# Layer norm, causal linear attention gated by a top-two expert network

A Trainium2 kernel in raw Bass, and a series of changes to it. Each change is traced through the code, then its result is given.

The kernel normalises 16 chunks of 128 tokens, runs causal attention with exponential features over groups of four heads, and routes tokens through top-two experts beside a shared expert. Each engine runs its own program, built around some of these: `group_0` for the first head group, `over_tiles` for the expert tiles in rings of three, and `other_groups` for the remaining head groups. `step` works ahead, projecting slot n + 5 and making features for slot n + 4, with two alternating positions in `stack_hi`, `stack_lo` and `squares`. The eight PSUM banks are shared between attention and the expert tiles. Only semaphores order the engines, and each wait names an absolute count, often computed from the group, step or tile index.

## The inputs

The reference program's inputs, by name, type and shape:

~~~text
L0_attn_x: float32 [1, 2048, 128]
L0_attn_Wq: float32 [128, 1024]
L0_attn_Wk: float32 [128, 1024]
L0_attn_Wv: float32 [128, 1024]
L0_attn_Wo: float32 [1024, 128]
L0_attn_W_feat: float32 [64, 128]
L0_ffn_Wr1: float32 [128, 32]
L0_ffn_br1: float32 [32]
L0_ffn_Wr2: float32 [32, 8]
L0_ffn_br2: float32 [8]
L0_ffn_Ws1: float32 [128, 512]
L0_ffn_bs1: float32 [512]
L0_ffn_Ws2: float32 [512, 128]
L0_ffn_bs2: float32 [128]
L0_ffn_We1: float32 [8, 128, 512]
L0_ffn_be1: float32 [8, 512]
L0_ffn_We2: float32 [8, 512, 128]
L0_ffn_be2: float32 [8, 128]
~~~

## The kernel

This version passes the check below. Parts that the changes do not touch are left out, as marked.

~~~python
from contextlib import ExitStack
import concourse.bass as bass
import concourse.mybir as mybir
F32 = mybir.dt.float32
F32R = mybir.dt.float32r
U32 = mybir.dt.uint32
I32 = mybir.dt.int32
ALU = mybir.AluOpType
ACT = mybir.ActivationFunctionType
AX = mybir.AxisListType
P = 128
HD = 64
NF = 128
HG = 4
NCHUNK = 16
UNIT = 4
TU = UNIT * P
EV = HD + 1
LN_EPS = 1e-5
EPS = 1e-6
def build(nc, x, Wq, Wk, Wv, Wo, W_feat, Wr1, br1, Wr2, br2, Ws1, bs1, Ws2, bs2, We1, be1, We2, be2, out):
    T, C = x.shape[1], x.shape[2]
    H = Wq.shape[1] // HD
    NG = H // HG
    GW = HG * HD
    NU = NCHUNK // UNIT
    R = Wr1.shape[1]
    E, _, I = We1.shape
    IB = I // P
    TOP = 2
    TILES = TOP * NCHUNK + E - 1
    SHIFT = P.bit_length() - 1
    RING = 3
# ... lines 34 to 36 left out
    x_slots = nc.dram_tensor("x_slots", (TILES * P, C), F32, kind="Internal").ap()
    y_slots = nc.dram_tensor("y_slots", (TILES * P, C), F32, kind="Internal").ap()
    with ExitStack() as ctx:
        def sb(name, shape, dt=F32):
            return ctx.enter_context(nc.sbuf_tensor(name, shape, dt))
        def sem(name):
            return ctx.enter_context(nc.semaphore(name))
# ... lines 44 to 116 left out
        EARLY = E + 1 - 4 * TU // I
# ... lines 118 to 128 left out
        bank = [ctx.enter_context(nc.psum_tensor(f"bank{i}", [P, 512], F32)) for i in range(8)]
        PROJ, VY, FEAT, SCORE, KTOK, OUT, STATE = bank[0], bank[1], bank[2:4], bank[4], bank[5], bank[6], bank[7]
# ... lines 131 to 133 left out
        r_in, b_in, e2_in, bd_in, e1b_in = sem("r_in"), sem("b_in"), sem("e2_in"), sem("bd_in"), sem("e1b_in")
        e1_in = [sem("e1_in0"), sem("e1_in1")]
        out_done = sem("out_done")
        consts_done = sem("consts_done")
        bd_zero = sem("bd_zero")
        half_done = sem("half_done")
        var_done, eps_done, pow_done, rstd_done = sem("var_done"), sem("eps_done"), sem("pow_done"), sem("rstd_done")
        r_split = sem("r_split")
        w_hi_done = [sem("wq_hi_done"), sem("wk_hi_done"), sem("wv_hi_done")]
        w_split = [sem("wq_split"), sem("wk_split"), sem("wv_split")]
        hi_done = sem("hi_done")
        e1_split, late_split = sem("e1_split"), sem("late_split")
        xn_done, xn_half_done = sem("xn_done"), sem("xn_half_done")
        xt_ready, xhi_done, xlo_done = sem("xt_ready"), sem("xhi_done"), sem("xlo_done")
        dve = sem("dve")
        rh_ready, rh_done, lg_ready = sem("rh_ready"), sem("rh_done"), sem("lg_ready")
        lg_done, ex_done, d_done, e2x_done = sem("lg_done"), sem("ex_done"), sem("d_done"), sem("e2x_done")
        w_done, wt_ready, wt_done = sem("w_done"), sem("wt_ready"), sem("wt_done")
        wf_high, wf_split = sem("wf_high"), sem("wf_split")
        proj_ready = sem("proj_ready")
        q_high, q_low, squared, sq_high = sem("q_high"), sem("q_low"), sem("squared"), sem("sq_high")
        sq_low = [sem("sq0_low"), sem("sq1_low")]
        feat_ready, phi_done = sem("feat_ready"), sem("phi_done")
        score_ready, masked = sem("score_ready"), sem("masked")
        ktok_ready, ktok_done = sem("ktok_ready"), sem("ktok_done")
        outp_ready, y_done = sem("outp_ready"), sem("y_done")
        vy_ready, v_done, yt_ready, yt_done = sem("vy_ready"), sem("v_done"), sem("yt_ready"), sem("yt_done")
# ... lines 161 to 169 left out
        l1_ready, l1_biased, l1_done = sem("l1_ready"), sem("l1_biased"), sem("l1_done")
        ht_ready, ht_done = sem("ht_ready"), sem("ht_done")
        l2_ready, l2_done = sem("l2_ready"), sem("l2_done")
        stored = [sem(f"stored{i}") for i in range(RING)]
        gathered, combined = [sem(f"gathered{i}") for i in range(4)], sem("combined")
        g_done, m_done, res_done = sem("g_done"), sem("m_done"), sem("res_done")
        block = ctx.enter_context(nc.Block())
        FEAT_AHEAD, PROJ_AHEAD = 4, 5
        KEPT = NCHUNK + FEAT_AHEAD
        def group_0(step, after, between):
            for i in range(-PROJ_AHEAD, NCHUNK):
                step(0, i, (0, KEPT))
                between(i)
            after(0)
        def slot_kept(step):
            step(1, -1, (KEPT, NG * NCHUNK))
        def other_groups(eng, step, after, between, first_chunk):
            slots = (KEPT, NG * NCHUNK)
            first_chunk()
            with eng.Fori(1, NG - 1) as g:
                for i in range(NCHUNK):
                    step(g, i, slots)
                after(g)
            for i in range(NCHUNK):
                step(NG - 1, i, slots)
                between(i)
            after(NG - 1)
        def proj_bank(i):
            return SCORE if i < 0 and (i + PROJ_AHEAD) % 2 else PROJ
        def ahead(g, i, by, slots):
            return not isinstance(g, int) or slots[0] <= g * NCHUNK + i + by < slots[1]
        HEADS = ((slice(0, HD), 0), (slice(HD, P), 1))
        def nothing(i):
            pass
        L1_AHEAD, X_AHEAD, LOAD_AHEAD = 2, RING, 2 * RING
        assert TILES > 2 * LOAD_AHEAD
        def over_tiles(eng, turn, shared_end, attention_start):
            for s in range(-LOAD_AHEAD, RING):
                turn(s, s % RING, s // RING)
                if s == -L1_AHEAD:
                    shared_end()
            with eng.Fori(1, (TILES - LOAD_AHEAD) // RING) as r:
                for k in range(RING):
                    turn(r * RING + k, k, r)
            for s in range(TILES - LOAD_AHEAD, TILES):
                turn(s, s % RING, s // RING)
                if s == TILES - 1 - L1_AHEAD:
                    attention_start()
        def within(s, by):
            return not isinstance(s, int) or 0 <= s + by < TILES
        RESPLIT = {9: (0, 14), 11: (1, 16), 12: (2, 16)}
        GATHERS = {i: (i // 3 * 4 + 2, i // 3 * 4 + 3) if i % 3 == 2 else (i // 3 * 4 + i % 3,) for i in range(NCHUNK // 4 * 3)}
        GATE_STEP = 13
        FINISHES = (4, 8, 12, 15, 16)
        ROUTER = {-5: (0, 1), -4: (2, 3)}
        LOGITS = {-3: (0, 1), -2: (2,), -1: (3,)}
        RANK_STEP = 5
        WEIGHTS_STEP = NCHUNK - 2
        ZERO_DMAS = -(-TILES // NCHUNK)
        @block.sync
        def _(sp):
            for u in range(NU):
                sp.dma_start(x_sb[:, u * UNIT:(u + 1) * UNIT, :], x_d[:, u * UNIT:(u + 1) * UNIT, :]).then_inc(x_in[u], 16)
            for j, (src, arrived) in enumerate(((Wq, w_in[0]), (Wk, w_in[1]), (Wv, w_in[2]))):
                sp.dma_start(w_raw[:, j, :], src[:, 0:GW]).then_inc(arrived, 16)
            sp.wait_ge(bd_zero, 1)
            sp.dma_start(wr1[:, 0:R], Wr1).then_inc(r_in, 16)
            sp.dma_start(br1_c[:, :], br1.rearrange("(r a) -> r a", a=1)).then_inc(r_in, 16)
            sp.dma_start(wr2[0:R, :], Wr2).then_inc(r_in, 16)
            sp.dma_start(wr2[R:R + 1, :], br2.rearrange("(a e) -> a e", a=1)).then_inc(r_in, 16)
            sp.dma_start(wf_raw[0:HD, 0, :], W_feat).then_inc(wf_in, 16)
            sp.dma_start(wf_raw[HD:P, 1, :], W_feat).then_inc(wf_in, 16)
            sp.dma_start(wo[:, :, :], Wo.rearrange("(b p) c -> p b c", p=P)).then_inc(wo_in, 16)
            for j, src in enumerate((Wq, Wk, Wv)):
                sp.wait_ge(w_split[j], 1)
                sp.dma_start(w_raw[:, j, :], src[:, GW:2 * GW]).then_inc(w_in[j], 16)
            def first_layer(e):
                if e >= EARLY + 2:
                    sp.wait_ge(late_split, e - 1 - EARLY)
                elif e >= 2:
                    sp.wait_ge(e1_split, e - 1)
                sp.dma_start(e1_raw[:, e % 2, :], Ws1 if e == 0 else We1[e - 1]).then_inc(e1_in[e % 2], 16)
# ... lines 252 to 273 left out
            for u in range(NU):
                sp.wait_ge(scattered[u], 16 * TOP * UNIT)
            x_by_tile = x_slots.rearrange("(n p) c -> p n c", p=P)
            y_by_tile = y_slots.rearrange("(n p) c -> p n c", p=P)
            def turn(s, k, r):
                if within(s, LOAD_AHEAD):
                    if not isinstance(s, int) or s >= -X_AHEAD:
                        sp.wait_ge(t_ready, s + (X_AHEAD + 1))
                    sp.dma_start(x_ring[:, k, :], x_by_tile[:, bass.ds(s + LOAD_AHEAD, 1), :]).then_inc(tile_in[k], 16)
                if within(s, 0):
                    sp.wait_ge(l2_done, s + 1)
                    sp.dma_start(y_by_tile[:, bass.ds(s, 1), :], y_ring[:, k, :]).then_inc(stored[k], 16)
            over_tiles(sp, turn, lambda: None, lambda: None)
            with sp.Fori(1, NG - 1) as g:
                for j, src in enumerate((Wq, Wk, Wv)):
                    sp.wait_ge(w_split[j], g + 1)
                    sp.dma_start(w_raw[:, j, :], src[:, bass.ds((g + 1) * GW, GW)]).then_inc(w_in[j], 16)
            for j, (first, upto) in enumerate(zip((0,) + FINISHES, FINISHES)):
                sp.wait_ge(res_done, j + 1)
                sp.dma_start(out_d[:, first:upto, :], x_sb[:, first:upto, :]).then_inc(out_done, 16)
            sp.wait_ge(out_done, 16 * len(FINISHES))
        @block.gpsimd
        def _(pool):
            nc.gpsimd.memset(ident[:, :], 0.0).then_inc(consts_done, 1)
            pool.wait_ge(consts_done, 1)
            nc.gpsimd.affine_select(out=ident[:, :], in_=ident[:, :], compare_op=ALU.not_equal, fill=1.0, base=0,
                                    pattern=[[-1, P]], channel_multiplier=1).then_inc(consts_done, 1)
            nc.gpsimd.memset(minus_half[:, :], -0.5)
            nc.gpsimd.memset(s1_rows[:, :], 0.0)
            nc.gpsimd.memset(wr1[:, :], 0.0).then_inc(bd_zero, 1)
            nc.gpsimd.memset(ones[:, :], 1.0)
            nc.gpsimd.memset(before[:, :], 1.0)
            nc.gpsimd.iota(iota_t[:, :, :], pattern=[[1, TILES], [0, E - 1]], base=0, channel_multiplier=0,
                           allow_small_or_imprecise_dtypes=True)
            nc.gpsimd.iota(iota_e[:, :, :], pattern=[[0, NCHUNK], [1, E]], base=0, channel_multiplier=0,
                           allow_small_or_imprecise_dtypes=True)
            nc.gpsimd.memset(causal[:, :], 1.0).then_inc(consts_done, 1)
            pool.wait_ge(consts_done, 3)
            nc.gpsimd.affine_select(out=causal[:, :], in_=causal[:, :], compare_op=ALU.is_ge, fill=0.0, base=0,
                                    pattern=[[1, P]], channel_multiplier=-1)
            for u in range(NU):
                part = slice(u * UNIT, (u + 1) * UNIT)
                pool.wait_ge(var_done, u + 1)
                nc.gpsimd.tensor_scalar(rstd[:, part], mean_var[:, part, 1], LN_EPS, None, ALU.add).then_inc(eps_done, 1)
                pool.wait_ge(eps_done, u + 1)
                nc.gpsimd.tensor_tensor(rstd[:, part], rstd[:, part], minus_half[:, part], ALU.pow).then_inc(pow_done, 1)
            nc.gpsimd.affine_select(out=before[:, :], in_=before[:, :], compare_op=ALU.is_gt, fill=0.0, base=0,
                                    pattern=[[1, P]], channel_multiplier=-1).then_inc(consts_done, 1)
            splits = [0]
            def split(hi, lo, raw):
                nc.gpsimd.tensor_copy(hi, raw).then_inc(hi_done, 1)
                splits[0] += 1
                pool.wait_ge(hi_done, splits[0])
                return nc.gpsimd.tensor_tensor(lo, raw, hi.bitcast(F32), ALU.subtract)
            pool.wait_ge(r_in, 64)
            split(wr1_hi, wr1_lo, wr1[:, :]).then_inc(r_split, 1)
            nc.gpsimd.memset(v1[:, :, :, :, HD:EV], 1.0).then_inc(consts_done, 1)
            pool.wait_ge(r_split, 1)
            pool.wait_ge(consts_done, 5)
            def step(g, i, slots):
                if ahead(g, i, PROJ_AHEAD, slots):
                    s = (i + PROJ_AHEAD) % 2
                    slot_end = g * NCHUNK + (i + PROJ_AHEAD + 1)
                    def low(rows, h):
                        return nc.gpsimd.tensor_tensor(stack_lo[rows, s, h, :], squares[rows, s, :],
                                                       stack_hi[rows, s, h, :].bitcast(F32), ALU.subtract)
                    if not isinstance(slot_end, int) or slot_end > 1:
                        pool.wait_ge(sq_low[0], slot_end - 1)
                        pool.wait_ge(sq_low[1], slot_end - 1)
                    pool.wait_ge(sq_high, slot_end * 2 - 1)
                    low(slice(HD, P), 0).then_inc(sq_low[0], 1)
                    if i >= 0:
                        pool.wait_ge(sq_low[0], slot_end)
                        pool.wait_ge(sq_high, slot_end * 2)
                        low(slice(0, HD), 1).then_inc(sq_low[1], 1)
            def scatter(k, n):
                nc.gpsimd.indirect_dma_start(x_slots, bass.IndirectOffsetOnAxis(ap=slot[:, k, n:n + 1], axis=0),
                                             xn[:, n, :], None).then_inc(scattered[n // UNIT], 16)
            SCATTER_STEP = RANK_STEP + 3
            def first_layer(e):
                pool.wait_ge(e1_in[e % 2], 16 * (e // 2 + 1))
                split(e1_hi[:, e, :], e1_lo[:, e, :], e1_raw[:, e % 2, :]).then_inc(e1_split, 1)
            def between(i):
                if -1 <= i < EARLY + 1:
                    pool.wait_ge(sq_low[0], i + PROJ_AHEAD + 1)
                    pool.wait_ge(sq_low[1], i + PROJ_AHEAD + 1)
                if i == -1:
                    nc.gpsimd.memset(s_sum[:, :, :], 0.0).then_inc(consts_done, 1)
                    pool.wait_ge(consts_done, 6)
                if i == 0:
                    nc.gpsimd.memset(be2_bd[:, :, :], 0.0).then_inc(bd_zero, 1)
                    pool.wait_ge(bd_zero, 2)
                if 1 <= i < EARLY + 1:
                    first_layer(i - 1)
                    pool.wait_ge(e1_split, i)
                if i >= SCATTER_STEP:
# ... lines 370 to 376 left out
                    if i + 1 + PROJ_AHEAD < KEPT:
                        pool.wait_ge(scattered[n // UNIT], 16 * TOP * (n % UNIT + 1))
            def after(g):
                pass
            group_0(step, after, between)
            def gather_chunks(i):
                for n in GATHERS.get(i, ()):
                    if n == 0:
                        for k in range(RING):
                            pool.wait_ge(stored[k], 16 * (TILES // RING))
                    if n >= 4:
                        pool.wait_ge(combined, n - 3)
                    for k in range(TOP):
                        nc.gpsimd.indirect_dma_start(got[:, n % 4, k, :], None, y_slots,
                                                     bass.IndirectOffsetOnAxis(ap=slot[:, k, n:n + 1], axis=0)).then_inc(gathered[n % 4], 16)
                for n in GATHERS.get(i, ()):
                    pool.wait_ge(gathered[n % 4], 16 * TOP * (n // 4 + 1))
            slot_kept(step)
            other_groups(pool, step, after, gather_chunks, lambda: None)
        @block.tensor
        def _(pe):
            def mm3(dst, l_hi, l_lo, r_hi, r_lo, start=True, stop=True):
                nc.tensor.matmul(dst, l_hi, r_hi, start=start, stop=False)
                nc.tensor.matmul(dst, l_hi, r_lo, start=False, stop=False)
                return nc.tensor.matmul(dst, l_lo, r_hi, start=False, stop=stop)
            pe.wait_ge(consts_done, 2)
# ... lines 403 to 408 left out
            router_bank = [bank[5], bank[6], bank[7], bank[5]]
            def step(g, i, slots):
                n = g * NCHUNK + i
                u, c = (i // UNIT) % 2, i % UNIT
                attends = i >= 0
                if attends:
                    if c == 0:
                        pe.wait_ge(phi_done, n * 2 + 2 * UNIT)
                    for h in range(HG):
                        last = nc.tensor.matmul(SCORE[:, h * P:(h + 1) * P], phi[:, u, 1, h, c * P:(c + 1) * P],
# ... lines 419 to 427 left out
                def feature(h):
                    j = n + FEAT_AHEAD
                    s = (i + FEAT_AHEAD) % 2
                    if h == 0:
                        pe.wait_ge(q_low, j + 1)
                    pe.wait_ge(sq_low[h], j + 1)
                    if not isinstance(j, int) or j > 0:
                        pe.wait_ge(phi_done, j * 2 + (h - 1))
                    mm3(FEAT[h][:, :], wf_hi[:, h, :], wf_lo[:, h, :], stack_hi[:, s, h, :],
                        stack_lo[:, s, h, :]).then_inc(feat_ready, 1)
# ... lines 438 to 450 left out
                def values():
                    j = (i + FEAT_AHEAD) % NCHUNK
                    if j == 0:
                        pe.wait_ge(w_split[2], g + (i + FEAT_AHEAD) // NCHUNK + 1)
                    if i > -FEAT_AHEAD:
                        pe.wait_ge(v_done, n + FEAT_AHEAD)
                    last = mm3(VY[:, 0:GW], xT_hi[:, j * P:(j + 1) * P], xT_lo[:, j * P:(j + 1) * P],
                               w_hi[:, 2, :], w_lo[:, 2, :])
                    last.then_inc(vy_ready, 1)
# ... lines 460 to 505 left out
            def output(g, i, dst):
                pe.wait_ge(yt_done, g * NCHUNK + (i + 1))
                for p in range(2):
                    last = nc.tensor.matmul(dst[:, 384:384 + C], yT[:, p, :], wo[:, bass.ds(g * 2 + p, 1), :],
                                            start=(p == 0), stop=(p == 1))
                last.then_inc(st_ready, 1)
            def after(g):
                if not isinstance(g, int) or g > 0:
                    output(g, NCHUNK - 1, OUT)
# ... lines 515 to 545 left out
            def shared_first(u):
                for b in range(IB):
                    if u == 0 and b == 1:
                        output(0, NCHUNK - 1, OUT)
                    if u > 0:
                        pe.wait_ge(h_done, (u - 1) * IB + b + 1)
                    cols = slice(b * P, (b + 1) * P)
                    t = slice(u * TU, (u + 1) * TU)
                    mm3(bank[b][:, :], e1_hi[:, 0, cols], e1_lo[:, 0, cols], xT_hi[:, t], xT_lo[:, t]).then_inc(h_ready, 1)
            def shared_second(u):
                pe.wait_ge(h_done, (u + 1) * IB)
                if u >= 2:
                    pe.wait_ge(o_done, u - 1)
                dst = bank[4 + u % 2]
                nc.tensor.matmul(dst[:, :], wtokT[:, :], be2_bd[:, u * UNIT:(u + 1) * UNIT, :], start=True,
                                 stop=False, skip_group_check=True)
                for c in range(UNIT):
                    for b in range(IB):
                        last = nc.tensor.matmul(dst[:, c * P:(c + 1) * P], hid[:, u % 2, b, c * P:(c + 1) * P],
                                                e2[:, E, b, :], start=False, stop=(b == IB - 1), skip_group_check=True)
                last.then_inc(o_ready, 1)
# ... lines 567 to 583 left out
            def expert_of(k):
                return pe.snap(experts[k], min_val=0, max_val=E - 1)
            def turn(s, k, r):
                if within(s, 0):
                    if isinstance(s, int) and s == 0:
                        pe.wait_ge(o_done, NU)
                    pe.wait_ge(l1_done, s + 1)
                    for b in range(IB):
                        last = nc.tensor.transpose(bank[4][:, b * P:(b + 1) * P], h_tile[:, k, b * P:(b + 1) * P], ident[:, :])
                    last.then_inc(ht_ready, 1)
                if within(s, X_AHEAD):
                    if not isinstance(s, int) or s > -X_AHEAD:
                        pe.wait_ge(t_lo, s + X_AHEAD)
                    pe.wait_ge(tile_in[k], (r + X_AHEAD // RING + 1) * 16)
                    nc.tensor.transpose(bank[3][:, 0:P], x_ring[:, k, :], ident[:, :]).then_inc(t_ready, 1)
                if within(s, L1_AHEAD):
                    kk = (k + L1_AHEAD) % RING
                    if not within(s, X_AHEAD):
                        pe.wait_ge(t_lo, s + (L1_AHEAD + 1))
                    of = expert_of(kk)
                    mm3(bank[kk][:, :], xg_hi[:, kk, :], xg_lo[:, kk, :], e1_hi[:, 1:, :][:, bass.ds(of, 1), :],
                        e1_lo[:, 1:, :][:, bass.ds(of, 1), :]).then_inc(l1_ready, 1)
                if within(s, 0):
                    of = expert_of(k)
                if within(s, X_AHEAD):
                    pe.reg_load(experts[k], expert[0:1, bass.ds(s + X_AHEAD, 1)])
                if within(s, 0):
                    for b in range(IB):
                        if b % (IB // 2) == 0:
                            pe.wait_ge(ht_done, s * 2 + (b // (IB // 2) + 1))
                        last = nc.tensor.matmul(bank[5 + k][:, 0:C], hT_tile[:, b, :], e2[:, bass.ds(of, 1), b, :],
                                                start=(b == 0), stop=(b == IB - 1))
                    last.then_inc(l2_ready, 1)
            over_tiles(pe, turn, lambda: shared_second(NU - 1), lambda: slot_kept(step))
            other_groups(pe, step, after, nothing, lambda: pe.wait_ge(l2_done, TILES))
        @block.scalar
        def _(act):
            def normalise(u):
                act.wait_ge(rstd_done, u + 1)
                for n in range(u * UNIT + UNIT // 2, (u + 1) * UNIT):
                    last = nc.scalar.activation(xn[:, n, :], x_sb[:, n, :], ACT.Identity, bias=minus_mean[:, n:n + 1],
                                                scale=rstd[:, n:n + 1])
                last.then_inc(xn_half_done, 1)
            def high_part(u):
                act.wait_ge(xt_ready, u + 1)
                nc.scalar.copy(xT_hi[:, u * TU:(u + 1) * TU], bank[u][:, :]).then_inc(xhi_done, 1)
            normalise(0)
            normalise(1)
            high_part(0)
            normalise(2)
            act.wait_ge(w_in[0], 16)
            nc.scalar.copy(w_hi[:, 0, :], w_raw[:, 0, :]).then_inc(w_hi_done[0], 1)
            high_part(1)
            normalise(3)
            high_part(2)
            high_part(3)
            for j in range(1, 3):
                act.wait_ge(w_in[j], 16)
                nc.scalar.copy(w_hi[:, j, :], w_raw[:, j, :]).then_inc(w_hi_done[j], 1)
            act.wait_ge(r_in, 64)
            router_bank = [bank[5], bank[6], bank[7], bank[5]]
            def step(g, i, slots):
                n = g * NCHUNK + i
                if i in RESPLIT and (not isinstance(g, int) or g == 0):
                    j, readers = RESPLIT[i]
                    act.wait_ge(w_in[j], g * 16 + 32)
                    act.wait_ge(vy_ready if j == 2 else proj_ready, g * NCHUNK + readers)
                    nc.scalar.copy(w_hi[:, j, :], w_raw[:, j, :]).then_inc(w_hi_done[j], 1)
                if 0 <= i < NCHUNK - 1:
                    act.wait_ge(ktok_ready, g * (NCHUNK - 1) + (i + 1))
                    nc.scalar.copy(k_tok[:, :, :], KTOK[:, :]).then_inc(ktok_done, 1)
                def features(h):
                    b, u = i % UNIT, (i + FEAT_AHEAD) // UNIT % 2
                    act.wait_ge(feat_ready, n * 2 + (2 * FEAT_AHEAD + h + 1))
                    nc.scalar.activation(phi[:, u, b // 2, b % 2 * 2 + h, :], FEAT[h][:, :], ACT.Exp).then_inc(phi_done, 1)
                def values():
                    act.wait_ge(vy_ready, n + FEAT_AHEAD + 1)
                    if i >= 0:
                        act.wait_ge(yt_ready, n + 1)
                    if i == -FEAT_AHEAD:
                        act.wait_ge(consts_done, 5)
                    nc.scalar.copy(v1[:, (i + FEAT_AHEAD) // UNIT % 2, i % UNIT, :, 0:HD],
                                   VY[:, 0:GW].rearrange("p (h d) -> p h d", d=HD)).then_inc(v_done, 1)
                if ahead(g, i, PROJ_AHEAD, slots):
                    s = (i + PROJ_AHEAD) % 2
                    act.wait_ge(proj_ready, n + PROJ_AHEAD + 1)
                    nc.scalar.activation(squares[HD:P, s, :], proj_bank(i)[0:HD, :], ACT.Square)
                    nc.scalar.activation(squares[0:HD, s, :], proj_bank(i)[HD:P, :], ACT.Square).then_inc(squared, 1)
                    act.wait_ge(squared, n + PROJ_AHEAD + 1)
                    nc.scalar.copy(stack_hi[HD:P, s, 0, :], squares[HD:P, s, :]).then_inc(sq_high, 1)
                    nc.scalar.copy(stack_hi[0:HD, s, 1, :], squares[0:HD, s, :]).then_inc(sq_high, 1)
                    if i >= 0:
                        for rows, h in HEADS:
                            last = nc.scalar.copy(stack_hi[rows, s, h, :], proj_bank(i)[rows, :])
                        last.then_inc(q_high, 1)
                if i < 0 and ahead(g, i, FEAT_AHEAD, slots):
                    values()
                if ahead(g, i, FEAT_AHEAD, slots):
                    features(0)
                    features(1)
                    if i >= 0:
                        values()
                if i >= 0:
                    act.wait_ge(yt_ready, n + 1)
                    nc.scalar.copy(yT[:, :, :], VY[:, GW:2 * GW]).then_inc(yt_done, 1)
            def after(g):
                pass
            def between(i):
                for u in ROUTER.get(i, ()):
                    act.wait_ge(rh_ready, u + 1)
                    nc.scalar.activation(hr[0:R, u * TU:(u + 1) * TU], router_bank[u][0:R, :], ACT.Relu,
                                         bias=br1_c[:, :]).then_inc(rh_done, 1)
                if i == WEIGHTS_STEP:
                    act.wait_ge(wt_ready, 1)
                    nc.scalar.copy(wtokT[:, :], KTOK[:, 0:P])
                    nc.scalar.copy(s1_b[:, :], KTOK[:, P:P + IB]).then_inc(wt_done, 1)
                if i == 1:
                    act.wait_ge(lgs_done, 1)
                    nc.scalar.activation(gate[:, :, :], gate[:, :, :], ACT.Exp).then_inc(ex_done, 1)
                if i == 3:
                    act.wait_ge(d_done, 1)
                    nc.scalar.activation(row2[:, :], row2[:, :], ACT.Exp, scale=0.5).then_inc(e2x_done, 1)
            group_0(step, after, between)
            act.wait_ge(wt_done, 1)
            for u in range(NU):
                for b in range(IB):
                    act.wait_ge(h_ready, u * IB + b + 1)
                    nc.scalar.activation(hid[:, u % 2, b, :], bank[b][:, :], ACT.Silu,
                                         bias=s1_b[:, b:b + 1]).then_inc(h_done, 1)
            def turn(s, k, r):
                if within(s, 0):
                    act.wait_ge(ht_ready, s + 1)
                    for half in range(2):
                        b = slice(half * IB // 2, (half + 1) * IB // 2)
                        nc.scalar.copy(hT_tile[:, b, :], bank[4][:, b.start * P:b.stop * P]).then_inc(ht_done, 1)
                if within(s, X_AHEAD):
                    act.wait_ge(t_ready, s + (X_AHEAD + 1))
                    nc.scalar.copy(xg_hi[:, k, :], bank[3][:, 0:P]).then_inc(t_hi, 1)
                if within(s, L1_AHEAD):
                    kk = (k + L1_AHEAD) % RING
                    act.wait_ge(l1_biased, s + (L1_AHEAD + 1))
                    nc.scalar.activation(h_tile[:, kk, :], h_tile[:, kk, :], ACT.Silu).then_inc(l1_done, 1)
            over_tiles(act, turn, lambda: None, lambda: slot_kept(step))
            def gate_steps(i):
                if i == GATE_STEP:
                    act.wait_ge(combined, NCHUNK)
                    nc.scalar.activation(acc[:, :, :], acc[:, :, :], ACT.Silu).then_inc(g_done, 1)
            other_groups(act, step, after, gate_steps, lambda: None)
        @block.vector
        def _(vec):
            chain = [0]
            def link(ins):
                chain[0] += 1
                ins.then_inc(dve, 1)
                vec.wait_ge(dve, chain[0])
# ... lines 739 to 741 left out
            def moments(u):
                vec.wait_ge(x_in[u], 16)
                for n in range(u * UNIT, (u + 1) * UNIT):
                    last = nc.vector.bn_stats(stats[:, n, :], x_sb[:, n, :])
                link(last)
                for n in range(u * UNIT, (u + 1) * UNIT):
                    last = nc.vector.bn_aggr(mean_var[:, n, :], stats[:, n, :])
                last.then_inc(var_done, 1)
            def scale(u):
                part = slice(u * UNIT, (u + 1) * UNIT)
                vec.wait_ge(pow_done, u + 1)
                nc.vector.scalar_tensor_tensor(minus_mean[:, part], mean_var[:, part, 0], -1.0, rstd[:, part],
                                               ALU.mult, ALU.mult).then_inc(rstd_done, 1)
                for n in range(u * UNIT, u * UNIT + UNIT // 2):
                    last = nc.vector.tensor_scalar(xn[:, n, :], x_sb[:, n, :], mean_var[:, n, 0:1], rstd[:, n:n + 1],
                                                   ALU.subtract, ALU.mult)
                last.then_inc(xn_done, 1)
            def low_part(u):
                vec.wait_ge(xhi_done, u + 1)
                t = slice(u * TU, (u + 1) * TU)
                nc.vector.tensor_tensor(xT_lo[:, t], bank[u][:, :], xT_hi[:, t].bitcast(F32),
                                        ALU.subtract).then_inc(xlo_done, 1)
# ... lines 764 to 786 left out
            def step(g, i, slots):
                n = g * NCHUNK + i
                if i in RESPLIT and (not isinstance(g, int) or g == 0):
                    j = RESPLIT[i][0]
                    vec.wait_ge(w_hi_done[j], g + 2)
                    nc.vector.tensor_tensor(w_lo[:, j, :], w_raw[:, j, :], w_hi[:, j, :].bitcast(F32),
                                            ALU.subtract).then_inc(w_split[j], 1)
                if i >= 0:
                    vec.wait_ge(score_ready, n + 1)
                    nc.vector.tensor_tensor(probs[:, :, :], SCORE[:, :].rearrange("p (h q) -> p h q", q=P),
                                            causal[:, :].unsqueeze(1).to_broadcast([P, HG, P]), ALU.mult).then_inc(masked, 1)
                def stack_q():
                    s = (i + PROJ_AHEAD) % 2
                    if i < 0:
                        vec.wait_ge(squared, n + PROJ_AHEAD + 1)
                        for rows, h in HEADS:
                            last = nc.vector.tensor_copy(stack_hi[rows, s, h, :], proj_bank(i)[rows, :])
                        last.then_inc(q_high, 1)
                    vec.wait_ge(q_high, n + PROJ_AHEAD + 1)
                    for rows, h in HEADS:
                        last = nc.vector.tensor_tensor(stack_lo[rows, s, h, :], proj_bank(i)[rows, :],
                                                       stack_hi[rows, s, h, :].bitcast(F32), ALU.subtract)
                    last.then_inc(q_low, 1)
                if i < 0 and ahead(g, i, PROJ_AHEAD, slots):
                    stack_q()
                    s = (i + PROJ_AHEAD) % 2
                    vec.wait_ge(sq_high, (n + PROJ_AHEAD + 1) * 2)
                    nc.vector.tensor_tensor(stack_lo[0:HD, s, 1, :], squares[0:HD, s, :],
                                            stack_hi[0:HD, s, 1, :].bitcast(F32), ALU.subtract).then_inc(sq_low[1], 1)
                if i >= 0:
                    vec.wait_ge(outp_ready, n + 1)
                    o = OUT[:, 0:HG * EV].rearrange("p (h e) -> p h e", e=EV)
                    nc.vector.tensor_scalar(den[:, :], o[:, :, HD], NF * EPS, None, ALU.add).then_inc(den_done, 1)
                    vec.wait_ge(den_done, n * 2 + 1)
                    nc.vector.reciprocal(den[:, :], den[:, :]).then_inc(den_done, 1)
                    vec.wait_ge(den_done, n * 2 + 2)
                    nc.vector.tensor_tensor(y[:, :, :], o[:, :, 0:HD], den[:, :].unsqueeze(2).to_broadcast([P, HG, HD]),
                                            ALU.mult).then_inc(y_done, 1)
                    if ahead(g, i, PROJ_AHEAD, slots):
                        stack_q()
                    vec.wait_ge(st_ready, g * (NCHUNK + 1) + (i + 1))
                    if i > 0:
                        gather(i - 1, STATE)
                    if i < NCHUNK - 1:
                        new, old = state[:, (i + 1) % 2, :, :], state[:, i % 2, :, :]
                        delta = STATE[:, 0:HG * EV].rearrange("p (h e) -> p h e", e=EV)
                        if i == 0:
                            nc.vector.tensor_copy(new, delta).then_inc(st_done, 1)
                        else:
                            vec.wait_ge(st_done, g * (NCHUNK - 1) + i)
                            nc.vector.tensor_tensor(new, delta, old, ALU.add).then_inc(st_done, 1)
            def gather(i, src):
                nc.vector.tensor_tensor(s_sum[:, i, :], src[:, 384:384 + C], s_sum[:, i, :], ALU.add).then_inc(s_added, 1)
            def after(g):
                vec.wait_ge(st_ready, g * (NCHUNK + 1) + (NCHUNK + 1))
                gather(NCHUNK - 1, OUT)
            def bc(a, k=E):
                return a.unsqueeze(2).to_broadcast([P, NCHUNK, k])
# ... lines 845 to 919 left out
            def expert_sum(u):
                vec.wait_ge(scattered[u], 16 * TOP * UNIT)
                vec.wait_ge(o_ready, u + 1)
                nc.vector.tensor_tensor(acc[:, u * UNIT:(u + 1) * UNIT, :],
                                        bank[4 + u % 2][:, :].rearrange("p (n c) -> p n c", c=C),
                                        bs2_b[:, :].unsqueeze(1).to_broadcast([P, UNIT, C]), ALU.add).then_inc(o_done, 1)
            for u in range(NU - 1):
                expert_sum(u)
            vec.wait_ge(experts_done, 1)
            vec.wait_ge(e1b_in, 16)
            def turn(s, k, r):
                if within(s, L1_AHEAD):
                    kk = (k + L1_AHEAD) % RING
                    of = nc.vector.value_load(expert[0:1, bass.ds(s + L1_AHEAD, 1)], min_val=0, max_val=E - 1)
                    vec.wait_ge(l1_ready, s + (L1_AHEAD + 1))
                    nc.vector.tensor_tensor(h_tile[:, kk, :], bank[kk][:, :], e1_b[:, bass.ds(of, 1), :], ALU.add).then_inc(l1_biased, 1)
                if within(s, X_AHEAD):
                    vec.wait_ge(t_hi, s + (X_AHEAD + 1))
                    nc.vector.tensor_tensor(xg_lo[:, k, :], bank[3][:, 0:P], xg_hi[:, k, :].bitcast(F32),
                                            ALU.subtract).then_inc(t_lo, 1)
                if within(s, 0):
                    vec.wait_ge(l2_ready, s + 1)
                    if not isinstance(s, int) or s >= RING:
                        vec.wait_ge(stored[k], r * 16)
                    nc.vector.tensor_copy(y_ring[:, k, :], bank[5 + k][:, 0:C]).then_inc(l2_done, 1)
            over_tiles(vec, turn, lambda: expert_sum(NU - 1), lambda: slot_kept(step))
            finished = [0]
            def finish(upto):
                part = slice(finished[0], upto)
                finished[0] = upto
                vec.wait_ge(s_added, (NG - 1) * NCHUNK + upto)
                nc.vector.tensor_tensor(s_sum[:, part, :], s_sum[:, part, :], acc[:, part, :], ALU.mult).then_inc(m_done, 1)
                vec.wait_ge(m_done, FINISHES.index(upto) + 1)
                nc.vector.tensor_tensor(x_sb[:, part, :], x_sb[:, part, :], s_sum[:, part, :], ALU.add).then_inc(res_done, 1)
            def combine(i):
                for n in GATHERS.get(i - 1, ()):
                    vec.wait_ge(gathered[n % 4], 16 * TOP * (n // 4 + 1))
                    link(nc.vector.scalar_tensor_tensor(acc[:, n, :], got[:, n % 4, 0, :], tp[:, 0, n:n + 1],
                                                        acc[:, n, :], ALU.mult, ALU.add))
                    nc.vector.scalar_tensor_tensor(acc[:, n, :], got[:, n % 4, 1, :], tp[:, 1, n:n + 1],
                                                   acc[:, n, :], ALU.mult, ALU.add).then_inc(combined, 1)
                if i == GATE_STEP + 1:
                    vec.wait_ge(g_done, 1)
                    for upto in FINISHES[:3]:
                        finish(upto)
                if i == GATE_STEP + 2:
                    finish(FINISHES[3])
            other_groups(vec, step, after, combine, lambda: None)
            finish(FINISHES[4])
NAMES = ['L0_attn_x', 'L0_attn_Wq', 'L0_attn_Wk', 'L0_attn_Wv', 'L0_attn_Wo', 'L0_attn_W_feat',
         'L0_ffn_Wr1', 'L0_ffn_br1', 'L0_ffn_Wr2', 'L0_ffn_br2', 'L0_ffn_Ws1', 'L0_ffn_bs1', 'L0_ffn_Ws2',
         'L0_ffn_bs2', 'L0_ffn_We1', 'L0_ffn_be1', 'L0_ffn_We2', 'L0_ffn_be2']
def kernel(**inputs):
    import numpy as np
    import concourse.bacc as bacc
# ... lines 975 to 977 left out
    for name in NAMES:
        a = np.ascontiguousarray(inputs[name])
        arrays[name] = a
        args.append(nc.dram_tensor(name, a.shape, mybir.dt.from_np(a.dtype), kind="ExternalInput").ap())
    shape = arrays['L0_attn_x'].shape
    out = nc.dram_tensor("out", shape, F32, kind="ExternalOutput").ap()
# ... lines 984 to 986 left out
~~~

## The check

Each version is built for the chip and then run in the instruction-level simulator with its race detector on. The run must end, and the outputs must be finite and agree with the reference within bounds. A version can fail by a data race (a PSUM bank conflict among them), a semaphore race, a deadlock, NaN or inf, wrong values, a read of memory that it has not written, or a refusal by the build. The simulator fills memory that was never written with NaN and refuses most reads of bytes that still belong to an earlier tile.

## Change 1, to the kernel above

~~~diff
--- before.py
+++ after.py
@@ -608,9 +608,8 @@
                 if within(s, X_AHEAD):
                     pe.reg_load(experts[k], expert[0:1, bass.ds(s + X_AHEAD, 1)])
                 if within(s, 0):
+                    pe.wait_ge(ht_done, s + 1)
                     for b in range(IB):
-                        if b % (IB // 2) == 0:
-                            pe.wait_ge(ht_done, s * 2 + (b // (IB // 2) + 1))
                         last = nc.tensor.matmul(bank[5 + k][:, 0:C], hT_tile[:, b, :], e2[:, bass.ds(of, 1), b, :],
                                                 start=(b == 0), stop=(b == IB - 1))
                     last.then_inc(l2_ready, 1)
@@ -670,7 +669,7 @@
                     nc.scalar.activation(squares[HD:P, s, :], proj_bank(i)[0:HD, :], ACT.Square)
                     nc.scalar.activation(squares[0:HD, s, :], proj_bank(i)[HD:P, :], ACT.Square).then_inc(squared, 1)
                     act.wait_ge(squared, n + PROJ_AHEAD + 1)
-                    nc.scalar.copy(stack_hi[HD:P, s, 0, :], squares[HD:P, s, :]).then_inc(sq_high, 1)
+                    nc.scalar.copy(stack_hi[HD:P, s, 0, :], squares[HD:P, s, :])
                     nc.scalar.copy(stack_hi[0:HD, s, 1, :], squares[0:HD, s, :]).then_inc(sq_high, 1)
                     if i >= 0:
                         for rows, h in HEADS:
~~~

The change makes the tensor engine wait once per tile on `ht_done`, at `s + 1`, and drops the `sq_high` increment from the first of scalar's two `stack_hi` copies from `squares`. Two things are to be checked: whether `ht_done` at `s + 1` means that all of `hT_tile` holds tile `s`, and whether `sq_high` reaches every count that gpsimd and vector wait for.

Scalar still copies `hT_tile` in two halves per tile, and each half ends in `.then_inc(ht_done, 1)`. Tile s is whole at count 2s + 2, while the tensor engine waits once for s + 1. At s = 0 a count of 1 covers half the blocks, and at s = 1 tile 0 has already supplied the 2. That is a data race, but it is not met first: scalar increments `ht_done` only in `over_tiles`, after `group_0`.

In `group_0` scalar now increments `sq_high` once per step from i = -5, so the fourth increment belongs to i = -2. Vector at i = -4 waits for `(n + PROJ_AHEAD + 1) * 2`, which is 4, before its second increment of `sq_low[1]`; gpsimd adds to it only when i >= 0.

The tensor engine's `feature(1)` with j = 1 waits for `sq_low[1]` at 2, and makes the fourth `feat_ready`. Scalar's `features(1)` at i = -3 waits for `feat_ready` at 4 and stands before step -2. Vector waits for scalar, scalar for the tensor engine, and the tensor engine for vector: a deadlock.

Verdict: it deadlocks.

Result: the version deadlocked.

~~~text
DeadlockException: Deadlock detected!
simulate(): machine quiescent with 29 timeline(s) still parked — deadlock:
  core 0 I-1069: parked on SemWait { wait: SyncWait { sync_type: semaphore, id: 158, ant_name: Some("sq1_low"), wait_mode: sem_ge_imm, wait_value: Some(2), wait_reg: None }, receive_overhead_ns: 12 }
  core 0 I-295: parked on SemWait { wait: SyncWait { sync_type: semaphore, id: 158, ant_name: Some("sq1_low"), wait_mode: sem_ge_imm, wait_value: Some(2), wait_reg: None }, receive_overhead_ns: 8 }
  core 0 I-4431: parked on SemWait { wait: SyncWait { sync_type: semaphore, id: 159, ant_name: Some("feat_ready"), wait_mode: sem_ge_imm, wait_value: Some(4), wait_reg: None }, receive_overhead_ns: 8 }
[cut]
~~~

## Change 2, to the kernel above

~~~diff
--- before.py
+++ after.py
@@ -713,9 +713,7 @@
             def turn(s, k, r):
                 if within(s, 0):
                     act.wait_ge(ht_ready, s + 1)
-                    for half in range(2):
-                        b = slice(half * IB // 2, (half + 1) * IB // 2)
-                        nc.scalar.copy(hT_tile[:, b, :], bank[4][:, b.start * P:b.stop * P]).then_inc(ht_done, 1)
+                    nc.scalar.copy(hT_tile[:, :, :], bank[4][:, :]).then_inc(ht_done, 1)
                 if within(s, X_AHEAD):
                     act.wait_ge(t_ready, s + (X_AHEAD + 1))
                     nc.scalar.copy(xg_hi[:, k, :], bank[3][:, 0:P]).then_inc(t_hi, 1)
~~~

The change replaces scalar's two half copies from `bank[4]` into `hT_tile` with one whole copy that increments `ht_done` once per tile. Two things are to be checked: whether `hT_tile[:, :, :]` and `bank[4][:, :]` cover the same elements, and whether `ht_done` reaches each count that the tensor engine waits for before its matmuls read `hT_tile`.

The first-layer matmul fills all 512 columns of `bank[kk][:, :]` from rows of `We1`, whose length is I, so I is 512 and `IB = I // P` is 4. The two old copies took columns 0 to 255 and 256 to 511 of `bank[4]` into blocks 0, 1 and 2, 3 of `hT_tile`. The whole copy moves the same four blocks in the same order, so the contents are the same.

The tensor engine's waits are unchanged: before b = 0 it needs `ht_done` at s * 2 + 1, and before b = 2 at s * 2 + 2. Scalar now adds 1 per tile. For s = 0 the count of 1 admits blocks 0 and 1, and block 2 needs 2.

The second increment belongs to scalar's turn s = 1, behind `act.wait_ge(ht_ready, s + 1)`, which needs 2. `ht_ready` rises once per tile, on the last transpose, and the transposes of turn 1 follow the matmuls of turn 0 in the tensor engine's program. The tensor engine waits for scalar's second copy, and scalar waits for transposes that stand behind that wait. Neither can move.

Verdict: it deadlocks.

Result: the version deadlocked.

~~~text
DeadlockException: Deadlock detected!
simulate(): machine quiescent with 13 timeline(s) still parked — deadlock:
  Core 0: PE waits for ACT, ACT waits for PE.
  The program has branches, so an instruction said to be still to come may never run.
  Core 0: PE is stuck at I-7276 (FusedRegOps, just before kernel.py:614): ht_done (Sem200) is 1 and must be >= 2. ACT I-4846 (TensorCopy, kernel.py:716) would add 1, but ACT is stuck at it; 10 more instructions would add to it.
  Core 0: ACT is stuck at I-4846 (TensorCopy, kernel.py:716): ht_ready (Sem199) is 1 and must be >= 2. PE I-2145 (Matmult, kernel.py:592) would add 1, but comes 7 instructions after I-7276, where PE is stuck; 10 more instructions w
~~~

## Change 3, to the kernel above

This one passes the check and is taken as given; later changes start from it.

~~~diff
--- before.py
+++ after.py
@@ -173,6 +173,7 @@
         stored = [sem(f"stored{i}") for i in range(RING)]
         gathered, combined = [sem(f"gathered{i}") for i in range(4)], sem("combined")
         g_done, m_done, res_done = sem("g_done"), sem("m_done"), sem("res_done")
+        pool_m_done, pool_res_done = sem("pool_m_done"), sem("pool_res_done")
         block = ctx.enter_context(nc.Block())
         FEAT_AHEAD, PROJ_AHEAD = 4, 5
         KEPT = NCHUNK + FEAT_AHEAD
@@ -219,8 +220,9 @@
             return not isinstance(s, int) or 0 <= s + by < TILES
         RESPLIT = {9: (0, 14), 11: (1, 16), 12: (2, 16)}
         GATHERS = {i: (i // 3 * 4 + 2, i // 3 * 4 + 3) if i % 3 == 2 else (i // 3 * 4 + i % 3,) for i in range(NCHUNK // 4 * 3)}
-        GATE_STEP = 13
-        FINISHES = (4, 8, 12, 15, 16)
+        GATES = {12: (0,), 13: (1,), 14: (2, 3)}
+        POOL_PARTS = tuple((u * UNIT, (u + 1) * UNIT) for u in range(NU - 1))
+        DVE_PARTS = ((NCHUNK - UNIT, NCHUNK - 1), (NCHUNK - 1, NCHUNK))
         ROUTER = {-5: (0, 1), -4: (2, 3)}
         LOGITS = {-3: (0, 1), -2: (2,), -1: (3,)}
         RANK_STEP = 5
@@ -288,10 +290,11 @@
                 for j, src in enumerate((Wq, Wk, Wv)):
                     sp.wait_ge(w_split[j], g + 1)
                     sp.dma_start(w_raw[:, j, :], src[:, bass.ds((g + 1) * GW, GW)]).then_inc(w_in[j], 16)
-            for j, (first, upto) in enumerate(zip((0,) + FINISHES, FINISHES)):
-                sp.wait_ge(res_done, j + 1)
-                sp.dma_start(out_d[:, first:upto, :], x_sb[:, first:upto, :]).then_inc(out_done, 16)
-            sp.wait_ge(out_done, 16 * len(FINISHES))
+            for parts, complete in ((POOL_PARTS, pool_res_done), (DVE_PARTS, res_done)):
+                for j, (first, upto) in enumerate(parts):
+                    sp.wait_ge(complete, j + 1)
+                    sp.dma_start(out_d[:, first:upto, :], x_sb[:, first:upto, :]).then_inc(out_done, 16)
+            sp.wait_ge(out_done, 16 * (len(POOL_PARTS) + len(DVE_PARTS)))
         @block.gpsimd
         def _(pool):
             nc.gpsimd.memset(ident[:, :], 0.0).then_inc(consts_done, 1)
@@ -393,6 +396,13 @@
                     pool.wait_ge(gathered[n % 4], 16 * TOP * (n // 4 + 1))
             slot_kept(step)
             other_groups(pool, step, after, gather_chunks, lambda: None)
+            for j, (first, upto) in enumerate(POOL_PARTS):
+                part = slice(first, upto)
+                pool.wait_ge(g_done, j + 1)
+                pool.wait_ge(s_added, (NG - 1) * NCHUNK + upto)
+                nc.gpsimd.tensor_tensor(s_sum[:, part, :], s_sum[:, part, :], acc[:, part, :], ALU.mult).then_inc(pool_m_done, 1)
+                pool.wait_ge(pool_m_done, j + 1)
+                nc.gpsimd.tensor_tensor(x_sb[:, part, :], x_sb[:, part, :], s_sum[:, part, :], ALU.add).then_inc(pool_res_done, 1)
         @block.tensor
         def _(pe):
             def mm3(dst, l_hi, l_lo, r_hi, r_lo, start=True, stop=True):
@@ -723,11 +733,13 @@
                     kk = (k + L1_AHEAD) % RING
                     act.wait_ge(l1_biased, s + (L1_AHEAD + 1))
                     nc.scalar.activation(h_tile[:, kk, :], h_tile[:, kk, :], ACT.Silu).then_inc(l1_done, 1)
-            over_tiles(act, turn, lambda: None, lambda: slot_kept(step))
+            over_tiles(act, turn, lambda: None, lambda: None)
+            slot_kept(step)
             def gate_steps(i):
-                if i == GATE_STEP:
-                    act.wait_ge(combined, NCHUNK)
-                    nc.scalar.activation(acc[:, :, :], acc[:, :, :], ACT.Silu).then_inc(g_done, 1)
+                for u in GATES.get(i, ()):
+                    act.wait_ge(combined, (u + 1) * UNIT)
+                    part = slice(u * UNIT, (u + 1) * UNIT)
+                    nc.scalar.activation(acc[:, part, :], acc[:, part, :], ACT.Silu).then_inc(g_done, 1)
             other_groups(act, step, after, gate_steps, lambda: None)
         @block.vector
         def _(vec):
@@ -942,14 +954,14 @@
                     if not isinstance(s, int) or s >= RING:
                         vec.wait_ge(stored[k], r * 16)
                     nc.vector.tensor_copy(y_ring[:, k, :], bank[5 + k][:, 0:C]).then_inc(l2_done, 1)
-            over_tiles(vec, turn, lambda: expert_sum(NU - 1), lambda: slot_kept(step))
-            finished = [0]
-            def finish(upto):
-                part = slice(finished[0], upto)
-                finished[0] = upto
+            over_tiles(vec, turn, lambda: expert_sum(NU - 1), lambda: None)
+            slot_kept(step)
+            def finish(j):
+                first, upto = DVE_PARTS[j]
+                part = slice(first, upto)
                 vec.wait_ge(s_added, (NG - 1) * NCHUNK + upto)
                 nc.vector.tensor_tensor(s_sum[:, part, :], s_sum[:, part, :], acc[:, part, :], ALU.mult).then_inc(m_done, 1)
-                vec.wait_ge(m_done, FINISHES.index(upto) + 1)
+                vec.wait_ge(m_done, j + 1)
                 nc.vector.tensor_tensor(x_sb[:, part, :], x_sb[:, part, :], s_sum[:, part, :], ALU.add).then_inc(res_done, 1)
             def combine(i):
                 for n in GATHERS.get(i - 1, ()):
@@ -958,14 +970,11 @@
                                                         acc[:, n, :], ALU.mult, ALU.add))
                     nc.vector.scalar_tensor_tensor(acc[:, n, :], got[:, n % 4, 1, :], tp[:, 1, n:n + 1],
                                                    acc[:, n, :], ALU.mult, ALU.add).then_inc(combined, 1)
-                if i == GATE_STEP + 1:
-                    vec.wait_ge(g_done, 1)
-                    for upto in FINISHES[:3]:
-                        finish(upto)
-                if i == GATE_STEP + 2:
-                    finish(FINISHES[3])
+                if i == NCHUNK - 1:
+                    vec.wait_ge(g_done, NU)
+                    finish(0)
             other_groups(vec, step, after, combine, lambda: None)
-            finish(FINISHES[4])
+            finish(1)
 NAMES = ['L0_attn_x', 'L0_attn_Wq', 'L0_attn_Wk', 'L0_attn_Wv', 'L0_attn_Wo', 'L0_attn_W_feat',
          'L0_ffn_Wr1', 'L0_ffn_br1', 'L0_ffn_Wr2', 'L0_ffn_br2', 'L0_ffn_Ws1', 'L0_ffn_bs1', 'L0_ffn_Ws2',
          'L0_ffn_bs2', 'L0_ffn_We1', 'L0_ffn_be1', 'L0_ffn_We2', 'L0_ffn_be2']
~~~

## Change 4, on top of change 3

~~~diff
--- before.py
+++ after.py
@@ -151,7 +151,8 @@
         w_done, wt_ready, wt_done = sem("w_done"), sem("wt_ready"), sem("wt_done")
         wf_high, wf_split = sem("wf_high"), sem("wf_split")
         proj_ready = sem("proj_ready")
-        q_high, q_low, squared, sq_high = sem("q_high"), sem("q_low"), sem("squared"), sem("sq_high")
+        q_high, q_low, squared = sem("q_high"), sem("q_low"), sem("squared")
+        sq_high = [sem("sq0_high"), sem("sq1_high")]
         sq_low = [sem("sq0_low"), sem("sq1_low")]
         feat_ready, phi_done = sem("feat_ready"), sem("phi_done")
         score_ready, masked = sem("score_ready"), sem("masked")
@@ -317,8 +318,6 @@
             for u in range(NU):
                 part = slice(u * UNIT, (u + 1) * UNIT)
                 pool.wait_ge(var_done, u + 1)
-                nc.gpsimd.tensor_scalar(rstd[:, part], mean_var[:, part, 1], LN_EPS, None, ALU.add).then_inc(eps_done, 1)
-                pool.wait_ge(eps_done, u + 1)
                 nc.gpsimd.tensor_tensor(rstd[:, part], rstd[:, part], minus_half[:, part], ALU.pow).then_inc(pow_done, 1)
             nc.gpsimd.affine_select(out=before[:, :], in_=before[:, :], compare_op=ALU.is_gt, fill=0.0, base=0,
                                     pattern=[[1, P]], channel_multiplier=-1).then_inc(consts_done, 1)
@@ -331,6 +330,10 @@
             pool.wait_ge(r_in, 64)
             split(wr1_hi, wr1_lo, wr1[:, :]).then_inc(r_split, 1)
             nc.gpsimd.memset(v1[:, :, :, :, HD:EV], 1.0).then_inc(consts_done, 1)
+            for j in range(1, 3):
+                pool.wait_ge(w_in[j], 16)
+                nc.gpsimd.tensor_copy(w_hi[:, j, :], w_raw[:, j, :]).then_inc(w_hi_done[j], 1)
+            pool.wait_ge(w_hi_done[2], 1)
             pool.wait_ge(r_split, 1)
             pool.wait_ge(consts_done, 5)
             def step(g, i, slots):
@@ -343,11 +346,11 @@
                     if not isinstance(slot_end, int) or slot_end > 1:
                         pool.wait_ge(sq_low[0], slot_end - 1)
                         pool.wait_ge(sq_low[1], slot_end - 1)
-                    pool.wait_ge(sq_high, slot_end * 2 - 1)
+                    pool.wait_ge(sq_high[0], slot_end)
                     low(slice(HD, P), 0).then_inc(sq_low[0], 1)
                     if i >= 0:
                         pool.wait_ge(sq_low[0], slot_end)
-                        pool.wait_ge(sq_high, slot_end * 2)
+                        pool.wait_ge(sq_high[1], slot_end - (PROJ_AHEAD if isinstance(g, int) and g == 0 else PROJ_AHEAD + 1))
                         low(slice(0, HD), 1).then_inc(sq_low[1], 1)
             def scatter(k, n):
                 nc.gpsimd.indirect_dma_start(x_slots, bass.IndirectOffsetOnAxis(ap=slot[:, k, n:n + 1], axis=0),
@@ -647,9 +650,6 @@
             normalise(3)
             high_part(2)
             high_part(3)
-            for j in range(1, 3):
-                act.wait_ge(w_in[j], 16)
-                nc.scalar.copy(w_hi[:, j, :], w_raw[:, j, :]).then_inc(w_hi_done[j], 1)
             act.wait_ge(r_in, 64)
             router_bank = [bank[5], bank[6], bank[7], bank[5]]
             def step(g, i, slots):
@@ -680,9 +680,9 @@
                     nc.scalar.activation(squares[HD:P, s, :], proj_bank(i)[0:HD, :], ACT.Square)
                     nc.scalar.activation(squares[0:HD, s, :], proj_bank(i)[HD:P, :], ACT.Square).then_inc(squared, 1)
                     act.wait_ge(squared, n + PROJ_AHEAD + 1)
-                    nc.scalar.copy(stack_hi[HD:P, s, 0, :], squares[HD:P, s, :]).then_inc(sq_high, 1)
-                    nc.scalar.copy(stack_hi[0:HD, s, 1, :], squares[0:HD, s, :]).then_inc(sq_high, 1)
+                    nc.scalar.copy(stack_hi[HD:P, s, 0, :], squares[HD:P, s, :]).then_inc(sq_high[0], 1)
                     if i >= 0:
+                        nc.scalar.copy(stack_hi[0:HD, s, 1, :], squares[0:HD, s, :]).then_inc(sq_high[1], 1)
                         for rows, h in HEADS:
                             last = nc.scalar.copy(stack_hi[rows, s, h, :], proj_bank(i)[rows, :])
                         last.then_inc(q_high, 1)
@@ -758,7 +758,9 @@
                 link(last)
                 for n in range(u * UNIT, (u + 1) * UNIT):
                     last = nc.vector.bn_aggr(mean_var[:, n, :], stats[:, n, :])
-                last.then_inc(var_done, 1)
+                link(last)
+                part = slice(u * UNIT, (u + 1) * UNIT)
+                nc.vector.tensor_scalar(rstd[:, part], mean_var[:, part, 1], LN_EPS, None, ALU.add).then_inc(var_done, 1)
             def scale(u):
                 part = slice(u * UNIT, (u + 1) * UNIT)
                 vec.wait_ge(pow_done, u + 1)
@@ -822,7 +824,7 @@
                 if i < 0 and ahead(g, i, PROJ_AHEAD, slots):
                     stack_q()
                     s = (i + PROJ_AHEAD) % 2
-                    vec.wait_ge(sq_high, (n + PROJ_AHEAD + 1) * 2)
+                    link(nc.vector.tensor_copy(stack_hi[0:HD, s, 1, :], squares[0:HD, s, :]))
                     nc.vector.tensor_tensor(stack_lo[0:HD, s, 1, :], squares[0:HD, s, :],
                                             stack_hi[0:HD, s, 1, :].bitcast(F32), ALU.subtract).then_inc(sq_low[1], 1)
                 if i >= 0:
~~~

The change moves the epsilon add and some `stack_hi` copies to vector, moves two `w_hi` copies to gpsimd, and splits `sq_high` in two. Two things are to be checked: whether gpsimd's `sq_high[1]` thresholds match scalar's increments in every group, and whether vector's new copy into `stack_hi[0:HD, s, 1, :]` is ordered after the write of `squares` and the slot's earlier readers.

Scalar increments `sq_high[1]` only under `if i >= 0:`. In group 0, `KEPT` is 20, so i + 5 < 20 admits i = 0 to 14, and step i makes increment i + 1. There gpsimd waits for `slot_end - PROJ_AHEAD`, i + 6 - 5, the same number. `slot_kept(step)` runs step(1, -1) and adds none. Step (1, 0) makes increment 16; `slot_end` is 22 and the threshold 22 - 6 = 16. Both then advance by one per step, so every wait is met.

Vector's copy follows `stack_q()`, which for i < 0 waits for `squared`, incremented by the Square that writes `squares[0:HD, s, :]`. From slot 2 on, in scalar's strict FIFO, that Square follows an earlier step's `features(1)`, which waited for `feat_ready` of the slot two back, the last slot to use the same s. For slot 20 that is slot 18; after it the expert tiles use the same bytes, and vector has waited for `l2_ready` of every tile before `slot_kept(step)`. `link` holds the subtract until the copy completes.

`var_done` now sits on the epsilon add, ahead of gpsimd's `ALU.pow`. Gpsimd's `w_hi` copies follow that `pow`, which scalar's old copies also needed through `normalise(3)`, and the `r_in` loads, whose only wait in sync's program is for gpsimd's own earlier `bd_zero`, so no circle forms.

Verdict: it passes the check.

Result: the version passed the check.
